# A change to a kernel

A Trainium2 kernel in raw Bass. Each change is traced through the code before it is run; then its result is given, and at the end why.

## The inputs

The reference program's inputs, by name, type and shape:

~~~text
r_dense_features: float32 [2048, 128]
ids: int32 [2048, 26]
tbl_0: float32 [125000, 128]
tbl_1: float32 [12500, 128]
tbl_2: float32 [1000, 128]
tbl_3: float32 [1250, 128]
tbl_4: float32 [1000, 128]
tbl_5: float32 [1000, 128]
tbl_6: float32 [1000, 128]
tbl_7: float32 [12500, 128]
tbl_8: float32 [1250, 128]
tbl_9: float32 [12500, 128]
tbl_10: float32 [1000, 128]
tbl_11: float32 [12500, 128]
tbl_12: float32 [1250, 128]
tbl_13: float32 [1250, 128]
tbl_14: float32 [12500, 128]
tbl_15: float32 [1250, 128]
tbl_16: float32 [1250, 128]
tbl_17: float32 [1250, 128]
tbl_18: float32 [1250, 128]
tbl_19: float32 [12500, 128]
tbl_20: float32 [12500, 128]
tbl_21: float32 [12500, 128]
tbl_22: float32 [1250, 128]
tbl_23: float32 [1000, 128]
tbl_24: float32 [1000, 128]
tbl_25: float32 [1000, 128]
W_top1: float32 [607, 512]
b_top1: float32 [512]
W_top2: float32 [512, 256]
b_top2: float32 [256]
W_top3: float32 [256, 1]
~~~

## The kernel

This version passes the check below. Lines that stand in the diff are not repeated here, as marked.

~~~python
import concourse.bass as bass
from concourse import mybir
from contextlib import ExitStack
BATCH = 2048
# ... lines 5 to 48 stand in the diff
    f32r = mybir.dt.float32r
    i32 = mybir.dt.int32
    ALU = mybir.AluOpType
    RELU = mybir.ActivationFunctionType.Relu
    ctx = ExitStack()
# ... lines 54 to 107 stand in the diff
        dense_stored = sem("dense_stored")
# ... lines 109 to 157 stand in the diff
                sp.dma_start(w1_sb[0:n, 1 + c, :], w1[2 * P + at:2 * P + at + n, :]).then_inc(weights_loaded, 16)
            sp.dma_start(w2_sb[:], w2.rearrange("(c p) n -> p c n", p=P)).then_inc(weights_loaded, 16)
# ... lines 160 to 473 stand in the diff
    from concourse.bass_utils import run_bass_kernel_spmd
    def pair_row(i, j):
        a, b = sorted((ORDER[i], ORDER[j]))
        return P + a * (F - 1) - a * (a - 1) // 2 + b - a - 1
    w1_rows = list(range(P)) + list(range(P + PAIRS, P + PAIRS + P))
    w1_rows += [pair_row(i, j) for i in range(F) for j in range(i + 1, F)]
    ids = np.asarray(inputs["ids"])
    arrays = {
        "dense": np.asarray(inputs["r_dense_features"]),
        "ids_tiles": ids.reshape(BATCH // P, P, NUM_TABLES),
        "ids_rows": ids.T[list(LOOKED_UP)],
        "w1": np.asarray(inputs["W_top1"])[w1_rows],
        "b1": np.asarray(inputs["b_top1"]).reshape(H1C, P).T,
        "w2": np.asarray(inputs["W_top2"]),
        "b2": np.asarray(inputs["b_top2"]).reshape(H2C, P).T,
        "w3": np.asarray(inputs["W_top3"]).reshape(H2C, P).T,
        "identity": np.eye(P, dtype=np.float32),
        "row_numbers": np.arange(ROWS, dtype=np.float32).reshape(KP, KT),
# ... lines 492 to 504 stand in the diff
~~~

## The check

Each version is built for the chip and then run in the instruction-level simulator with its race detector on. The run must end, and the outputs must be finite and agree with the reference within bounds. A version can fail by a data race, a semaphore race, a deadlock, NaN or inf, wrong values, a read of memory that it has not written, or a refusal by the build. The simulator fills memory that was never written with NaN and refuses most reads of bytes that still belong to an earlier tile. The race detector takes semaphore waits and drains, with what follows from them, as order. Queue order serves between TensorE's matmuls and transposes, except in the row-tile case below; on another engine it does not order a compute instruction's write after an earlier compute instruction's read, whatever the distance. It also counts as data races, when nothing orders them, two engines on one PSUM bank and 32-partition quadrant, reads included; two matmuls from different row tiles of one tiling mode into one bank and quadrant; and two Pool instructions in which different Q7 cores both read or both write the same 16 partitions, the cores being counted from each operand's start partition. A wait on an engine's compute instruction covers its earlier compute instructions. Most reads of SBUF or PSUM bytes last written under another tensor's name are refused, padding included.

## Change 1, to the kernel above

~~~diff
--- before.py
+++ after.py
@@ -5,44 +5,39 @@
 P = 128
 NUM_TABLES = 26
 F = NUM_TABLES + 1
-PAIRS = F * (F - 1) // 2
-LOOKED_UP = (2, 4, 5, 6, 10, 23)
+FM = F - 1
+PAIRS = F * FM // 2
+LOOKED_UP = (2, 4, 5, 6, 10, 23, 24)
 GATHERED = tuple(f for f in range(NUM_TABLES) if f not in LOOKED_UP)
 ORDER = (0,) + tuple(1 + f for f in GATHERED + LOOKED_UP)
 X = len(LOOKED_UP)
-NG = len(GATHERED)
-NT = 1 + NG
+NT = 1 + len(GATHERED)
 ROWS = 1000
 KT = 8
 KP = ROWS // KT
+B = 32
 TILES = 4
 GROUPS = BATCH // (P * TILES)
+ALL_TILES = GROUPS * TILES
 GS = P * TILES
-XC = X // 2
+QUADS = P // 4
 PAIR_SAMPLES = 2 * P
+CHUNKS = ((0, 1, 2, 3), (4, 5, 6))
+HALF = 2
 TB = 4
-NB = -(-NT // TB)
+NB = NT // TB
 QB = 4
-GB = P // (4 * QB)
-FS = 32
+GB = QUADS // QB
+ZC = [(c, min(P, PAIRS - c)) for c in range(0, PAIRS, P)]
+PAIR_AT = [sum(FM - k for k in range(i)) for i in range(F)]
 H1, H2 = 512, 256
 H1C, H2C = H1 // P, H2 // P
-ZC = [(c, min(P, PAIRS - c)) for c in range(0, PAIRS, P)]
-CB = [list(range(i, min(i + TB, F - 1))) for i in range(0, F - 1, TB)]
-USE_D = len(CB)
-USE_L1 = USE_D + len(ZC)
-USE_L2 = USE_L1 + H1C
-USE_L3 = USE_L2 + H2C
+USE_L2 = H1C
+USE_L3 = H1C + H2C
 USES = USE_L3 + 1
-PAIR_AT = [sum(F - 1 - k for k in range(i)) for i in range(F)]
-def same_bank_before(use):
-    bank = mlp_bank(use)
-    u = use - 1
-    while (mlp_bank(u) if u >= 0 else mlp_bank(u + USES)) != bank:
-        u -= 1
-    return u
-def mlp_bank(use):
-    return use % 2
+assert NT % TB == 0 and NB % 2 == 1 and sum(len(c) for c in CHUNKS) == X
+def counts(value):
+    return not isinstance(value, int) or value > 0
 def dlrm_kernel(nc, dense, ids_tiles, ids_rows, gathered_tables, looked_up_tables, w1, b1, w2, b2, w3,
                 identity_c, row_numbers_c, out):
     f32 = mybir.dt.float32
@@ -54,54 +49,56 @@
     with ctx:
         def sb(name, shape, dt=f32):
             return ctx.enter_context(nc.sbuf_tensor(name, shape, dt))
+        def bank(name):
+            return ctx.enter_context(nc.psum_tensor(name, [P, 512], f32))
         def sem(name):
             return ctx.enter_context(nc.semaphore(name))
         identity = sb("identity", [P, P])
         row_numbers = sb("row_numbers", [KP, KT])
         indices = sb("indices", [P, TILES, NUM_TABLES], i32)
-        ids_of_chunk = sb("ids_of_chunk", [P, XC * PAIR_SAMPLES], i32)
+        ids = [sb(f"ids{h}", [P, HALF, PAIR_SAMPLES], i32) for h in range(2)]
         rows = sb("rows", [P, 2, NT, P])
         table_hi = sb("table_hi", [KP, X, KT * P], f32r)
         table_lo = sb("table_lo", [KP, X, KT * P], f32r)
-        onehot = sb("onehot", [KP, KT, XC * PAIR_SAMPLES], f32r)
-        rows_t = sb("rows_t", [P, TILES, P, FS])
-        dots = sb("dots", [P, P, F])
-        dense_t = sb("dense_t", [P, 2, 4, P])
-        pairs = sb("pairs", [P, 4, H1])
+        onehot = sb("onehot", [KP, 2, KT, PAIR_SAMPLES], f32r)
+        rows_t = sb("rows_t", [P, TILES, QUADS, 4, B])
+        dots = sb("dots", [P, QUADS, FM])
+        turned = sb("turned", [P, FM, B])
+        pairs = sb("pairs", [P, PAIRS])
         pairs_t = sb("pairs_t", [P, len(ZC), GS])
+        dense_t = sb("dense_t", [P, 2, GS])
+        h1_t = sb("h1_t", [P, H1C, GS])
+        h2_t = sb("h2_t", [P, H2C, GS])
         w1_sb = sb("w1_sb", [P, 1 + len(ZC), H1])
         w2_sb = sb("w2_sb", [P, H1C, H2])
         w3_sb = sb("w3_sb", [P, H2C])
         b1_sb = sb("b1_sb", [P, H1C])
         b2_sb = sb("b2_sb", [P, H2C])
-        y_sb = sb("y_sb", [1, GS])
-        h1_t = pairs
-        h2_t = pairs_t
-        w1_dense2 = pairs_t[:, 0, :]
-        STAGED = 3
-        staged = [dots[:, :, :].rearrange("p q f -> p (q f)")[0:KP, s * KT * P:(s + 1) * KT * P]
-                  for s in range(STAGED)]
-        def bank(name):
-            return ctx.enter_context(nc.psum_tensor(name, [P, 512], f32))
+        y_sb = h2_t[0:1, 0, :]
+        w1_dense2 = pairs_t[:, 2, :]
+        staged = [h1_t[0:KP, 0:2, :].rearrange("p c n -> p (c n)"),
+                  h1_t[0:KP, 2:4, :].rearrange("p c n -> p (c n)"),
+                  pairs_t[0:KP, 0:2, :].rearrange("p c n -> p (c n)")]
+        STAGED = len(staged)
         transpose_banks = [bank(f"transpose_bank{i}") for i in range(2)]
         lookup_banks = [bank(f"lookup_bank{i}") for i in range(2)]
         dots_banks = [bank(f"dots_bank{i}") for i in range(2)]
-        mlp_banks = [bank(f"mlp_bank{i}") for i in range(2)]
+        layer_banks = [bank(f"layer_bank{i}") for i in range(2)]
         identity_loaded = sem("identity_loaded")
         numbers_loaded = sem("numbers_loaded")
         weights_loaded = sem("weights_loaded")
         table_staged = [sem(f"table_staged{s}") for s in range(STAGED)]
         hi_made = sem("hi_made")
         lo_made = sem("lo_made")
-        padding_cleared = sem("padding_cleared")
+        memory_cleared = sem("memory_cleared")
         dense_weights_summed = sem("dense_weights_summed")
         indices_loaded = [sem(f"indices_loaded{t}") for t in range(TILES)]
-        ids_loaded = sem("ids_loaded")
+        ids_loaded = [sem(f"ids_loaded{h}") for h in range(2)]
         dense_loaded = [sem(f"dense_loaded{s}") for s in range(2)]
+        gathers_begun = sem("gathers_begun")
         gathered = [[sem(f"gathered{s}_{b}") for b in range(NB)] for s in range(2)]
-        gathers_begun = sem("gathers_begun")
         onehot_made = sem("onehot_made")
-        lookup_done = sem("lookup_done")
+        looked_up = sem("looked_up")
         lookup_stored = sem("lookup_stored")
         transposed = sem("transposed")
         transposed_stored = sem("transposed_stored")
@@ -109,49 +106,75 @@
         dots_done = sem("dots_done")
         dots_stored_act = sem("dots_stored_act")
         dots_stored_dve = sem("dots_stored_dve")
-        mlp_done = sem("mlp_done")
-        mlp_stored = sem("mlp_stored")
+        dots_turned = sem("dots_turned")
+        pairs_packed = sem("pairs_packed")
+        pairs_transposed = sem("pairs_transposed")
+        pairs_t_stored = sem("pairs_t_stored")
+        layer_done = sem("layer_done")
+        layer_stored = sem("layer_stored")
         out_stored = sem("out_stored")
-        def tile_of(g, t):
-            return g * TILES + t
-        def chunk_end(tile):
-            return (tile + 1) * XC
-        def rows_t_of(tile_slot):
-            return rows_t[:, tile_slot, :, :].rearrange("p s f -> p f s")
+        def looked_up_before(g, t, k=0):
+            return (g * 2 + t // 2) * X + (len(CHUNKS[0]) if t % 2 else 0) + k
+        def lookup_slot(t, k):
+            return looked_up_before(0, t, k) % 2
+        def after(g, t):
+            return (g, t + 1) if t + 1 < TILES else (g + 1, 0)
+        FIRST_STEPS = [(0, 0), (0, 1), (0, 2)]
+        LAST = (GROUPS - 1, TILES - 1)
         block = ctx.enter_context(nc.Block())
         @block.sync
         def _(sp):
-            def load_tile(g, t, first):
-                tile = tile_of(g, t)
-                s = t % 2
-                if not first:
+            def load_indices(g, t):
+                tile = g * TILES + t
+                if counts(tile - 3):
                     sp.wait_ge(transposed, (tile - 3) * NB)
                 sp.dma_start(indices[:, t, :], ids_tiles[bass.ds(tile, 1), :, :].rearrange("a p f -> p (a f)")
                              ).then_inc(indices_loaded[t], 16)
-                if not (first and t < 2):
+            def load_dense(g, t):
+                tile = g * TILES + t
+                if counts(tile - 1):
                     sp.wait_ge(transposed, (tile - 1) * NB)
-                sp.dma_start(rows[:, s, 0, :], dense[bass.ds(tile * P, P), :]).then_inc(dense_loaded[s], 16)
-                if not (first and t == 0):
-                    sp.wait_ge(onehot_made, tile)
-                sp.dma_start(
-                    ids_of_chunk[:, :].rearrange("p (x n) -> p x n", x=XC),
-                    ids_rows[s * XC:(s + 1) * XC, bass.ds(g * GS + (t // 2) * PAIR_SAMPLES, PAIR_SAMPLES)]
-                    .partition_broadcast(P)).then_inc(ids_loaded, 16)
+                sp.dma_start(rows[:, t % 2, 0, :], dense[bass.ds(tile * P, P), :]
+                             ).then_inc(dense_loaded[t % 2], 16)
+            def load_ids(g, t, h):
+                tables = CHUNKS[t % 2][h * HALF:(h + 1) * HALF]
+                before = looked_up_before(g, t)
+                made = before if h else before - len(CHUNKS[(t + 1) % 2]) + HALF
+                if counts(made):
+                    sp.wait_ge(onehot_made, made)
+                sp.dma_start(ids[h][:, 0:len(tables), :],
+                             ids_rows[tables[0]:tables[-1] + 1,
+                                      bass.ds(g * GS + (t // 2) * PAIR_SAMPLES, PAIR_SAMPLES)]
+                             .partition_broadcast(P)).then_inc(ids_loaded[h], 16)
+            def load_tile(g, t):
+                load_indices(g, t)
+                load_ids(g, t, 0)
+                load_ids(g, t, 1)
+                load_dense(g, t)
             def stage_table(x):
+                s = x % STAGED
                 if x >= STAGED:
                     sp.wait_ge(lo_made, x - STAGED + 1)
                 full = KP // 16 * 16
                 src = looked_up_tables[x].rearrange("(p k) d -> p (k d)", k=KT)
-                sp.dma_start(staged[x % STAGED][0:full, :], src[0:full, :]).then_inc(table_staged[x % STAGED], 16)
-                sp.dma_start(staged[x % STAGED][full:KP, :], src[full:KP, :]).then_inc(table_staged[x % STAGED], 16)
-            load_tile(0, 0, True)
+                sp.dma_start(staged[s][0:full, :], src[0:full, :]).then_inc(table_staged[s], 16)
+                sp.dma_start(staged[s][full:KP, :], src[full:KP, :]).then_inc(table_staged[s], 16)
+            load_indices(0, 0)
+            stage_table(0)
+            load_ids(0, 0, 0)
             sp.dma_start(row_numbers[:], row_numbers_c).then_inc(numbers_loaded, 16)
-            for x in range(STAGED):
-                stage_table(x)
+            stage_table(1)
             sp.dma_start(identity[:], identity_c).then_inc(identity_loaded, 16)
-            for x in range(STAGED, X):
-                stage_table(x)
-            load_tile(0, 1, True)
+            load_dense(0, 0)
+            stage_table(2)
+            load_ids(0, 0, 1)
+            stage_table(3)
+            stage_table(4)
+            load_indices(0, 1)
+            stage_table(5)
+            stage_table(6)
+            load_ids(0, 1, 0)
+            load_dense(0, 1)
             sp.dma_start(w1_sb[:, 0, :], w1[0:P, :]).then_inc(weights_loaded, 16)
             sp.dma_start(w1_dense2, w1[P:2 * P, :]).then_inc(weights_loaded, 16)
             for c, (at, n) in enumerate(ZC):
@@ -160,314 +183,371 @@
             sp.dma_start(w3_sb[:], w3).then_inc(weights_loaded, 16)
             sp.dma_start(b1_sb[:], b1).then_inc(weights_loaded, 16)
             sp.dma_start(b2_sb[:], b2).then_inc(weights_loaded, 16)
-            for t in range(2, TILES):
-                load_tile(0, t, True)
+            load_indices(0, 2)
+            load_ids(0, 1, 1)
+            load_ids(0, 2, 0)
+            load_ids(0, 2, 1)
+            load_dense(0, 2)
+            load_tile(0, 3)
             with sp.Fori(1, GROUPS) as g:
                 for t in range(TILES):
-                    load_tile(g, t, False)
+                    load_tile(g, t)
         WEIGHT_LOADS = 2 + len(ZC) + 4
         @block.gpsimd
         def _(pool):
-            def gather_tile(g, t, first):
-                tile = tile_of(g, t)
-                s = t % 2
+            def gather_tile(g, t):
+                tile = g * TILES + t
                 pool.wait_ge(indices_loaded[t], (g + 1) * 16)
-                if not (first and t < 2):
+                if counts(tile - 1):
                     pool.wait_ge(transposed, (tile - 1) * NB)
                 pool.sem_inc(gathers_begun, 1)
                 for n, f in enumerate(GATHERED):
                     nc.gpsimd.indirect_dma_start(
-                        rows[:, s, 1 + n, :], None, gathered_tables[n],
-                        bass.IndirectOffsetOnAxis(indices[:, t, f:f + 1], 0)).then_inc(gathered[s][(1 + n) // TB], 16)
+                        rows[:, t % 2, 1 + n, :], None, gathered_tables[n],
+                        bass.IndirectOffsetOnAxis(indices[:, t, f:f + 1], 0)
+                    ).then_inc(gathered[t % 2][(1 + n) // TB], 16)
             for t in range(TILES):
-                gather_tile(0, t, True)
+                gather_tile(0, t)
             with pool.Fori(1, GROUPS) as g:
                 for t in range(TILES):
-                    gather_tile(g, t, False)
+                    gather_tile(g, t)
         @block.tensor
         def _(pe):
-            def look_up(g, t):
-                tile = tile_of(g, t)
-                pe.wait_ge(onehot_made, tile + 1)
-                for c in range(XC):
-                    x = (t % 2) * XC + c
-                    u = t * XC + c
-                    if not (isinstance(g, int) and g == 0 and u < 2):
-                        pe.wait_ge(lookup_stored, tile * XC + c - 1)
-                    into = lookup_banks[u % 2][:, 0:PAIR_SAMPLES]
-                    ids = onehot[:, :, c * PAIR_SAMPLES:(c + 1) * PAIR_SAMPLES]
-                    for k in range(KT):
-                        for half in (table_hi, table_lo):
-                            last = nc.tensor.matmul(into, half[:, x, k * P:(k + 1) * P], ids[:, k, :],
-                                                    start=(k == 0 and half is table_hi),
-                                                    stop=(k == KT - 1 and half is table_lo))
-                    last.then_inc(lookup_done, 1)
-            def transpose_rows(g, t):
-                tile = tile_of(g, t)
-                s = t % 2
-                pe.wait_ge(dense_loaded[s], (g * 2 + t // 2 + 1) * 16)
-                for b in range(NB):
-                    features = range(b * TB, min(NT, (b + 1) * TB))
-                    pe.wait_ge(gathered[s][b], (g * 2 + t // 2 + 1) * 16 * (len(features) - (b == 0)))
-                    u = t * NB + b
-                    if not (isinstance(g, int) and g == 0 and u < 2):
-                        pe.wait_ge(transposed_stored, tile * NB + b - 1)
-                    for i, f in enumerate(features):
-                        last = nc.tensor.transpose(transpose_banks[u % 2][:, i * P:(i + 1) * P],
-                                                   rows[:, s, f, :], identity[:])
-                    last.then_inc(transposed, 1)
-            def dot_products(g, t, first=False):
-                tile = tile_of(g, t)
+            def transpose_pairs(g, t, step):
+                tile = g * TILES + t
+                pe.wait_ge(pairs_packed, tile + 1)
+                pe.wait_ge(transposed_stored, step * NB - 1)
+                for c, (at, n) in enumerate(ZC):
+                    last = nc.tensor.transpose(transpose_banks[0][0:n, c * P:(c + 1) * P],
+                                               pairs[:, at:at + n], identity[:])
+                last.then_inc(pairs_transposed, 1)
+            def transpose_features(g, t, b):
+                tile = g * TILES + t
+                features = range(b * TB, (b + 1) * TB)
+                if b == 0:
+                    pe.wait_ge(dense_loaded[t % 2], (g * 2 + t // 2 + 1) * 16)
+                    if counts(tile):
+                        pe.wait_ge(transposed_stored, tile * NB)
+                elif b == 1:
+                    if counts(tile - 1):
+                        pe.wait_ge(pairs_t_stored, tile - 1)
+                else:
+                    pe.wait_ge(transposed_stored, tile * NB + b - 1)
+                pe.wait_ge(gathered[t % 2][b], (g * 2 + t // 2 + 1) * 16 * (TB - (b == 0)))
+                into = transpose_banks[(b + 1) % 2]
+                for i, f in enumerate(features):
+                    last = nc.tensor.transpose(into[:, i * P:(i + 1) * P], rows[:, t % 2, f, :], identity[:])
+                last.then_inc(transposed, 1)
+            def look_up(g, t, k):
+                x = CHUNKS[t % 2][k]
+                before = looked_up_before(g, t, k)
+                pe.wait_ge(onehot_made, before + 1)
+                if counts(before - 1):
+                    pe.wait_ge(lookup_stored, before - 1)
+                s = lookup_slot(t, k)
+                for n in range(KT):
+                    for half in (table_hi, table_lo):
+                        last = nc.tensor.matmul(lookup_banks[s][:, 0:PAIR_SAMPLES],
+                                                half[:, x, n * P:(n + 1) * P], onehot[:, s, n, :],
+                                                start=(n == 0 and half is table_hi),
+                                                stop=(n == KT - 1 and half is table_lo))
+                last.then_inc(looked_up, 1)
+            def dot_products(g, t):
+                tile = g * TILES + t
                 pe.wait_ge(transposed_stored, (tile + 1) * NB)
-                pe.wait_ge(lookup_stored, (tile - t % 2 + 2) * XC)
-                quads = rows_t[:, t, :, :].rearrange("p (q j) f -> p q j f", j=4)
+                pe.wait_ge(lookup_stored, (g * 2 + t // 2 + 1) * X)
                 for i in range(GB):
-                    if not (first and i < 2):
+                    if counts(tile * GB + i - 1):
                         pe.wait_ge(dots_stored_act, tile * GB + i - 1)
                         pe.wait_ge(dots_stored_dve, tile * GB + i - 1)
                     for b in range(QB):
-                        quad = quads[:, i * QB + b, :, :]
-                        last = nc.tensor.matmul(dots_banks[i % 2][:, b * 4 * F:(b + 1) * 4 * F],
-                                                quad.rearrange("p j f -> p (j f)"), quad[:, :, 0:F],
-                                                start=True, stop=True)
+                        quad = rows_t[:, t, i * QB + b, :, :]
+                        last = nc.tensor.matmul(dots_banks[i % 2][0:3 * B + FM, b * 4 * FM:(b + 1) * 4 * FM],
+                                                quad.rearrange("p j f -> p (j f)")[:, 1:1 + 3 * B + FM],
+                                                quad[:, :, 0:FM], start=True, stop=True)
                     last.then_inc(dots_done, 1)
-            def claim(g, use):
-                before = same_bank_before(use)
-                if before >= 0:
-                    pe.wait_ge(mlp_stored, g * USES + before + 1)
-                return mlp_banks[mlp_bank(use)]
-            def stage_c(g):
-                pe.wait_ge(dots_stored_act, (g + 1) * TILES * GB)
-                pe.wait_ge(dots_stored_dve, (g + 1) * TILES * GB)
-                for n, features in enumerate(CB):
-                    into = claim(g, n)
-                    for k, i in enumerate(features):
-                        last = nc.tensor.transpose(into[:, k * P:(k + 1) * P], dots[:, :, i], identity[:])
-                    last.then_inc(mlp_done, 1)
-            def stage_d(g):
-                pe.wait_ge(mlp_stored, g * USES + USE_D)
-                for c, (at, n) in enumerate(ZC):
-                    into = claim(g, USE_D + c)
-                    for j in range(4):
-                        last = nc.tensor.transpose(into[0:n, j * P:(j + 1) * P], pairs[:, j, at:at + n],
-                                                   identity[:])
-                    last.then_inc(mlp_done, 1)
-            def layer_1(g):
-                pe.wait_ge(mlp_stored, g * USES + USE_L1)
-                pe.wait_ge(dense_stored, (g + 1) * TILES)
-                for m in range(H1C):
-                    into = claim(g, USE_L1 + m)
-                    nc.tensor.matmul(into[:], w1_sb[:, 0, m * P:(m + 1) * P],
-                                     dense_t[:, bass.ds(g % 2, 1), :, :].rearrange("p g j q -> p (g j q)"),
+            def step(g, t, look_ups=True):
+                ahead = range(len(CHUNKS[(t + 1) % 2])) if look_ups else ()
+                transpose_features(g, t, 0)
+                transpose_features(g, t, 1)
+                for k, batches in enumerate(((2, 3), (4,), (), ())):
+                    if k in ahead:
+                        look_up(*after(g, t), k)
+                    for b in batches:
+                        transpose_features(g, t, b)
+            def layer_1(g, outputs, at=0, n=GS, banks_used=0):
+                for m in outputs:
+                    use = g * USES + banks_used + m
+                    if m >= 2 or banks_used:
+                        pe.wait_ge(layer_stored, use - 1)
+                    into = layer_banks[(banks_used + m) % 2][:, 0:n]
+                    nc.tensor.matmul(into, w1_sb[:, 0, m * P:(m + 1) * P],
+                                     dense_t[:, bass.ds(g % 2, 1), at:at + n].rearrange("p g s -> p (g s)"),
                                      start=True, stop=False)
-                    for c, (_, n) in enumerate(ZC):
-                        last = nc.tensor.matmul(into[:], w1_sb[0:n, 1 + c, m * P:(m + 1) * P],
-                                                pairs_t[0:n, c, :], start=False, stop=(c == len(ZC) - 1))
-                    last.then_inc(mlp_done, 1)
-            def layer_2(g):
-                pe.wait_ge(mlp_stored, g * USES + USE_L2)
+                    for c, (_, k) in enumerate(ZC):
+                        last = nc.tensor.matmul(into, w1_sb[0:k, 1 + c, m * P:(m + 1) * P],
+                                                pairs_t[0:k, c, at:at + n], start=False,
+                                                stop=(c == len(ZC) - 1))
+                    last.then_inc(layer_done, 1)
+            def layer_2(g, at=0, n=GS, banks_used=0):
+                pe.wait_ge(layer_stored, g * USES + banks_used + USE_L2)
                 for m in range(H2C):
-                    into = claim(g, USE_L2 + m)
+                    into = layer_banks[(banks_used + USE_L2 + m) % 2][:, 0:n]
                     for c in range(H1C):
-                        last = nc.tensor.matmul(into[:], w2_sb[:, c, m * P:(m + 1) * P], h1_t[:, c, :],
+                        last = nc.tensor.matmul(into, w2_sb[:, c, m * P:(m + 1) * P], h1_t[:, c, at:at + n],
                                                 start=(c == 0), stop=(c == H1C - 1))
-                    last.then_inc(mlp_done, 1)
-            def layer_3(g):
-                pe.wait_ge(mlp_stored, g * USES + USE_L3)
-                into = claim(g, USE_L3)
+                    last.then_inc(layer_done, 1)
+            def layer_3(g, at=0, n=GS, banks_used=0):
+                pe.wait_ge(layer_stored, g * USES + banks_used + USE_L3)
+                into = layer_banks[(banks_used + USE_L3) % 2]
                 for c in range(H2C):
-                    last = nc.tensor.matmul(into[0:1, :], w3_sb[:, c:c + 1], h2_t[:, c, :],
+                    last = nc.tensor.matmul(into[0:1, 0:n], w3_sb[:, c:c + 1], h2_t[:, c, at:at + n],
                                             start=(c == 0), stop=(c == H2C - 1))
-                last.then_inc(mlp_done, 1)
+                last.then_inc(layer_done, 1)
+            for k in range(len(CHUNKS[0])):
+                pe.wait_ge(lo_made, k + 1)
+                look_up(0, 0, k)
+                if k == 0:
+                    pe.wait_ge(identity_loaded, 16)
             pe.wait_ge(lo_made, X)
-            pe.wait_ge(hi_made, X)
-            pe.wait_ge(identity_loaded, 16)
-            pe.wait_ge(padding_cleared, 1)
+            step(0, 0)
+            pe.wait_ge(memory_cleared, 2)
+            dot_products(0, 0)
+            step(0, 1)
+            transpose_pairs(0, 0, 2)
+            dot_products(0, 1)
+            step(0, 2)
+            pe.wait_ge(weights_loaded, WEIGHT_LOADS * 16)
             pe.wait_ge(dense_weights_summed, 1)
-            pe.wait_ge(weights_loaded, WEIGHT_LOADS * 16)
-            for t in range(TILES):
-                look_up(0, t)
-                transpose_rows(0, t)
-                if t > 0:
-                    dot_products(0, t - 1, first=(t == 1))
-            with pe.Fori(1, GROUPS) as g:
-                look_up(g, 0)
-                transpose_rows(g, 0)
-                dot_products(g - 1, 3)
-                look_up(g, 1)
-                stage_c(g - 1)
-                transpose_rows(g, 1)
-                dot_products(g, 0)
-                stage_d(g - 1)
-                look_up(g, 2)
-                layer_1(g - 1)
-                transpose_rows(g, 2)
-                dot_products(g, 1)
-                layer_2(g - 1)
-                look_up(g, 3)
-                layer_3(g - 1)
-                transpose_rows(g, 3)
+            with pe.Fori(0, GROUPS - 1) as g:
+                T = g * TILES
+                transpose_pairs(g, 1, T + 3)
                 dot_products(g, 2)
-                pe.wait_ge(mlp_stored, g * USES)
-            dot_products(GROUPS - 1, 3)
-            stage_c(GROUPS - 1)
-            stage_d(GROUPS - 1)
-            layer_1(GROUPS - 1)
-            layer_2(GROUPS - 1)
-            layer_3(GROUPS - 1)
+                step(g, 3)
+                transpose_pairs(g, 2, T + 4)
+                dot_products(g, 3)
+                step(g + 1, 0)
+                transpose_pairs(g, 3, T + 5)
+                dot_products(g + 1, 0)
+                pe.wait_ge(pairs_t_stored, T + 4)
+                pe.wait_ge(dense_stored, T + 4)
+                layer_1(g, (0, 1))
+                step(g + 1, 1)
+                layer_1(g, (2, 3))
+                transpose_pairs(g + 1, 0, T + 6)
+                dot_products(g + 1, 1)
+                layer_2(g)
+                step(g + 1, 2)
+                layer_3(g)
+                pe.wait_ge(layer_stored, (g + 1) * USES)
+            g, t = LAST
+            transpose_pairs(g, 1, ALL_TILES - 1)
+            dot_products(g, 2)
+            step(g, t, look_ups=False)
+            dot_products(g, t)
+            transpose_pairs(g, 2, ALL_TILES)
+            pe.wait_ge(pairs_t_stored, ALL_TILES - 1)
+            pe.wait_ge(dense_stored, ALL_TILES)
+            LAST_SAMPLES = (0, GS)
+            transpose_banks.reverse()
+            transpose_pairs(g, 3, ALL_TILES)
+            transpose_banks.reverse()
+            pe.wait_ge(pairs_t_stored, ALL_TILES)
+            layer_1(g, range(H1C))
+            layer_2(g)
+            layer_3(g)
         ACT_BLOCKS = (0, 1, 2)
         DVE_BLOCKS = (3,)
         def dots_block(i, j):
-            return dots_banks[i % 2][32 * j:32 * j + 32, 0:QB * 4 * F].rearrange(
-                "p (b j f) -> p b j f", j=4, f=F)[:, :, j, :]
+            return dots_banks[i % 2][B * j:B * j + FM, 0:QB * 4 * FM].rearrange(
+                "p (b j f) -> p b j f", j=4, f=FM)[:, :, j, :]
         @block.scalar
         def _(act):
-            def store_look_ups(g, t):
-                tile = tile_of(g, t)
-                for c in range(XC):
-                    u = t * XC + c
-                    f = NT + (t % 2) * XC + c
-                    act.wait_ge(lookup_done, tile * XC + c + 1)
-                    pair = rows_t[:, t - t % 2:t - t % 2 + 2, :, :]
-                    nc.scalar.copy(pair[:, :, :, f],
-                                   lookup_banks[u % 2][:, 0:PAIR_SAMPLES].rearrange("p (a s) -> p a s", a=2)
-                                   ).then_inc(lookup_stored, 1)
-            def store_transposed(g, t):
-                tile = tile_of(g, t)
-                for b in range(NB):
-                    n = min(NT, (b + 1) * TB) - b * TB
-                    into = transpose_banks[(t * NB + b) % 2]
-                    act.wait_ge(transposed, tile * NB + b + 1)
-                    if b == 0:
-                        nc.scalar.copy(
-                            dense_t[:, bass.ds(g % 2, 1), :, t * 32:(t + 1) * 32].rearrange("p g j q -> p q (g j)"),
-                            into[:, 0:P].rearrange("p (q j) -> p q j", j=4)).then_inc(dense_stored, 1)
-                    nc.scalar.copy(rows_t_of(t)[:, b * TB:b * TB + n, :],
-                                   into[:, 0:n * P].rearrange("p (f s) -> p f s", f=n)
-                                   ).then_inc(transposed_stored, 1)
+            def store_look_up(g, t, k):
+                s = lookup_slot(t, k)
+                act.wait_ge(looked_up, looked_up_before(g, t, k) + 1)
+                pair = rows_t[:, t - t % 2:t - t % 2 + 2, :, :, NT + CHUNKS[t % 2][k]]
+                nc.scalar.copy(pair.rearrange("p a q j -> p a j q"),
+                               lookup_banks[s][:, 0:PAIR_SAMPLES].rearrange("p (a j q) -> p a j q", a=2, j=4)
+                               ).then_inc(lookup_stored, 1)
+            def store_features(g, t, b):
+                into = transpose_banks[(b + 1) % 2]
+                act.wait_ge(transposed, (g * TILES + t) * NB + b + 1)
+                if b == 0:
+                    nc.scalar.copy(dense_t[:, bass.ds(g % 2, 1), t * P:(t + 1) * P].rearrange("p g s -> p (g s)"),
+                                   into[:, 0:P]).then_inc(dense_stored, 1)
+                nc.scalar.copy(rows_t[:, t, :, :, b * TB:(b + 1) * TB].rearrange("p q j f -> p f j q"),
+                               into[:, :].rearrange("p (f j q) -> p f j q", f=TB, j=4)
+                               ).then_inc(transposed_stored, 1)
+            def step(g, t, look_ups=True):
+                ahead = range(len(CHUNKS[(t + 1) % 2])) if look_ups else ()
+                store_features(g, t, 0)
+                store_features(g, t, 1)
+                for k, batches in enumerate(((2, 3), (4,), (), ())):
+                    if k in ahead:
+                        store_look_up(*after(g, t), k)
+                    for b in batches:
+                        store_features(g, t, b)
             def store_dots(g, t):
-                tile = tile_of(g, t)
+                tile = g * TILES + t
+                if counts(tile):
+                    act.wait_ge(dots_turned, tile)
                 for i in range(GB):
                     act.wait_ge(dots_done, tile * GB + i + 1)
-                    q = t * 32 + i * QB
                     for j in ACT_BLOCKS:
-                        last = nc.scalar.copy(dots[32 * j:32 * j + 32, q:q + QB, :], dots_block(i, j))
+                        last = nc.scalar.copy(dots[B * j:B * j + FM, i * QB:(i + 1) * QB, :], dots_block(i, j))
                     last.then_inc(dots_stored_act, 1)
-            def store_layer_1(g):
-                for m in range(H1C):
-                    act.wait_ge(mlp_done, g * USES + USE_L1 + m + 1)
-                    nc.scalar.activation(h1_t[:, m, :], mlp_banks[mlp_bank(USE_L1 + m)][:], RELU,
-                                         bias=b1_sb[:, m:m + 1]).then_inc(mlp_stored, 1)
-            def store_layer_2(g):
+            def store_layer_1(g, outputs, at=0, n=GS, banks_used=0):
+                for m in outputs:
+                    act.wait_ge(layer_done, g * USES + banks_used + m + 1)
+                    nc.scalar.activation(h1_t[:, m, at:at + n], layer_banks[(banks_used + m) % 2][:, 0:n], RELU,
+                                         bias=b1_sb[:, m:m + 1]).then_inc(layer_stored, 1)
+            def store_layer_2(g, at=0, n=GS, banks_used=0):
                 for m in range(H2C):
-                    act.wait_ge(mlp_done, g * USES + USE_L2 + m + 1)
-                    nc.scalar.activation(h2_t[:, m, :], mlp_banks[mlp_bank(USE_L2 + m)][:], RELU,
-                                         bias=b2_sb[:, m:m + 1]).then_inc(mlp_stored, 1)
-            def store_layer_3(g):
-                act.wait_ge(mlp_done, g * USES + USES)
-                nc.scalar.copy(y_sb[0:1, :].rearrange("p (q j) -> p j q", j=4),
-                               mlp_banks[mlp_bank(USE_L3)][0:1, :].rearrange("p (j q) -> p j q", j=4)
-                               ).then_inc(mlp_stored, 1)
-                act.wait_ge(mlp_stored, g * USES + USES)
-                act.dma_start(out[0:1, bass.ds(g * GS, GS)], y_sb[:]).then_inc(out_stored, 16)
+                    act.wait_ge(layer_done, g * USES + banks_used + USE_L2 + m + 1)
+                    nc.scalar.activation(h2_t[:, m, at:at + n],
+                                         layer_banks[(banks_used + USE_L2 + m) % 2][:, 0:n], RELU,
+                                         bias=b2_sb[:, m:m + 1]).then_inc(layer_stored, 1)
+            def store_layer_3(g, at=0, n=GS, banks_used=0):
+                act.wait_ge(layer_done, g * USES + banks_used + USES)
+                nc.scalar.copy(y_sb[:, at:at + n], layer_banks[(banks_used + USE_L3) % 2][0:1, 0:n]
+                               ).then_inc(layer_stored, 1)
+                act.wait_ge(layer_stored, g * USES + banks_used + USES)
+                act.dma_start(out[0:1, bass.ds(g * GS + at, n)], y_sb[:, at:at + n]).then_inc(out_stored, 16)
             for x in range(X):
                 act.wait_ge(table_staged[x % STAGED], (x // STAGED + 1) * 32)
                 nc.scalar.copy(table_hi[:, x, :], staged[x % STAGED]).then_inc(hi_made, 1)
+            for k in range(len(CHUNKS[0])):
+                store_look_up(0, 0, k)
+            step(0, 0)
+            act.wait_ge(memory_cleared, 2)
+            store_dots(0, 0)
+            step(0, 1)
+            store_dots(0, 1)
+            step(0, 2)
             act.wait_ge(weights_loaded, WEIGHT_LOADS * 16)
-            for t in range(TILES):
-                store_look_ups(0, t)
-                store_transposed(0, t)
-                if t > 0:
-                    store_dots(0, t - 1)
-            with act.Fori(1, GROUPS) as g:
-                store_look_ups(g, 0)
-                store_transposed(g, 0)
-                store_dots(g - 1, 3)
-                store_look_ups(g, 1)
-                store_transposed(g, 1)
-                store_dots(g, 0)
-                store_look_ups(g, 2)
-                store_layer_1(g - 1)
-                store_transposed(g, 2)
-                store_dots(g, 1)
-                store_layer_2(g - 1)
-                store_look_ups(g, 3)
-                store_layer_3(g - 1)
-                store_transposed(g, 3)
+            with act.Fori(0, GROUPS - 1) as g:
                 store_dots(g, 2)
-                act.wait_ge(out_stored, g * 16)
-            store_dots(GROUPS - 1, 3)
-            store_layer_1(GROUPS - 1)
-            store_layer_2(GROUPS - 1)
-            store_layer_3(GROUPS - 1)
+                step(g, 3)
+                store_dots(g, 3)
+                step(g + 1, 0)
+                store_dots(g + 1, 0)
+                store_layer_1(g, (0, 1))
+                step(g + 1, 1)
+                store_layer_1(g, (2, 3))
+                store_dots(g + 1, 1)
+                store_layer_2(g)
+                step(g + 1, 2)
+                store_layer_3(g)
+                act.wait_ge(out_stored, (g + 1) * 16)
+            g, t = LAST
+            store_dots(g, 2)
+            step(g, t, look_ups=False)
+            store_dots(g, t)
+            store_layer_1(g, range(H1C))
+            store_layer_2(g)
+            store_layer_3(g)
             act.wait_ge(out_stored, GROUPS * 16)
         @block.vector
         def _(dve):
-            def start_onehot(g, t, first=False):
-                tile = tile_of(g, t)
-                dve.wait_ge(ids_loaded, (tile + 1) * 16)
-                if not first:
-                    dve.wait_ge(lookup_done, tile * XC)
-            def make_onehot(k):
-                return nc.vector.tensor_scalar(onehot[:, k, :], ids_of_chunk[0:KP, :],
-                                               row_numbers[:, k:k + 1], None, ALU.is_equal)
+            def start_onehot(g, t, k):
+                h = k // HALF
+                before = looked_up_before(g, t, k)
+                dve.wait_ge(ids_loaded[h], (g * TILES + t + 1) * 16)
+                if counts(before - 1):
+                    dve.wait_ge(looked_up, before - 1)
+            def make_onehot(t, k, n):
+                return nc.vector.tensor_scalar(onehot[:, lookup_slot(t, k), n, :],
+                                               ids[k // HALF][0:KP, k % HALF, :],
+                                               row_numbers[:, n:n + 1], None, ALU.is_equal)
+            def whole_onehot(g, t, k):
+                start_onehot(g, t, k)
+                for n in range(KT):
+                    last = make_onehot(t, k, n)
+                last.then_inc(onehot_made, 1)
             def store_dots(g, t, i):
-                tile = tile_of(g, t)
+                tile = g * TILES + t
                 dve.wait_ge(dots_done, tile * GB + i + 1)
-                q = t * 32 + i * QB
                 for j in DVE_BLOCKS:
-                    last = nc.vector.tensor_copy(dots[32 * j:32 * j + 32, q:q + QB, :], dots_block(i, j))
+                    last = nc.vector.tensor_copy(dots[B * j:B * j + FM, i * QB:(i + 1) * QB, :], dots_block(i, j))
                 last.then_inc(dots_stored_dve, 1)
-            def step(g, t, dots_of, first=False):
-                start_onehot(g, t, first)
-                AHEAD = 2
-                for k in range(AHEAD):
-                    make_onehot(k)
+            def pack_pairs(g, t):
+                tile = g * TILES + t
+                dve.wait_ge(dots_stored_act, (tile + 1) * GB)
+                dve.wait_ge(dots_stored_dve, (tile + 1) * GB)
+                nc.vector.transpose(turned[:, :, :], dots[:, :, :].rearrange("p q i -> p i q")
+                                    ).then_inc(dots_turned, 1)
+                dve.wait_ge(dots_turned, tile + 1)
+                if counts(tile):
+                    dve.wait_ge(pairs_transposed, tile)
+                for i in range(FM):
+                    last = nc.vector.tensor_copy(pairs[:, PAIR_AT[i]:PAIR_AT[i + 1]], turned[:, i, i:FM])
+                last.then_inc(pairs_packed, 1)
+            def store_pairs_t(g, t, banks=transpose_banks):
+                tile = g * TILES + t
+                dve.wait_ge(pairs_transposed, tile + 1)
+                for c in range(0, len(ZC), 2):
+                    n = ZC[c][1]
+                    cs = min(2, len(ZC) - c)
+                    last = nc.vector.tensor_copy(
+                        pairs_t[0:n, c:c + cs, t * P:(t + 1) * P],
+                        banks[0][0:n, c * P:(c + cs) * P].rearrange("p (c s) -> p c s", c=cs))
+                last.then_inc(pairs_t_stored, 1)
+            def step(g, t, dots_of, look_ups=True):
+                ahead = after(g, t)
+                if look_ups:
+                    start_onehot(*ahead, 0)
                 for i in range(GB):
-                    if dots_of is not None:
-                        store_dots(*dots_of, i)
-                    if i + AHEAD < KT:
-                        last = make_onehot(i + AHEAD)
-                last.then_inc(onehot_made, 1)
-            def store_stage_c(g):
-                for n, features in enumerate(CB):
-                    dve.wait_ge(mlp_done, g * USES + n + 1)
-                    into = mlp_banks[mlp_bank(n)]
-                    for k, i in enumerate(features):
-                        after = into[:, k * P:(k + 1) * P].rearrange("p (j f) -> p j f", j=4)[:, :, i + 1:F]
-                        last = nc.vector.tensor_copy(pairs[:, :, PAIR_AT[i]:PAIR_AT[i + 1]], after)
-                    last.then_inc(mlp_stored, 1)
-            def store_stage_d(g):
-                for c, (_, n) in enumerate(ZC):
-                    dve.wait_ge(mlp_done, g * USES + USE_D + c + 1)
-                    nc.vector.tensor_copy(pairs_t[0:n, c, :], mlp_banks[mlp_bank(USE_D + c)][0:n, :]
-                                          ).then_inc(mlp_stored, 1)
-            nc.vector.memset(rows_t[:, :, :, F:FS], 0.0).then_inc(padding_cleared, 1)
-            for x in range(X):
+                    store_dots(*dots_of, i)
+                    if look_ups:
+                        if i == GB // 2:
+                            start_onehot(*ahead, 1)
+                        for n in range(2):
+                            j = (2 * i + n) % KT
+                            last = make_onehot(ahead[1], (2 * i + n) // KT, j)
+                            if j == KT - 1:
+                                last.then_inc(onehot_made, 1)
+                pack_pairs(*dots_of)
+                if look_ups:
+                    for k in range(2, len(CHUNKS[(t + 1) % 2])):
+                        whole_onehot(*ahead, k)
+            nc.vector.memset(dots[:], 0.0).then_inc(memory_cleared, 1)
+            nc.vector.memset(rows_t[:, :, :, :, F:B], 0.0).then_inc(memory_cleared, 1)
+            dve.wait_ge(numbers_loaded, 16)
+            def make_lo(x):
                 dve.wait_ge(table_staged[x % STAGED], (x // STAGED + 1) * 32)
                 dve.wait_ge(hi_made, x + 1)
                 nc.vector.tensor_tensor(table_lo[:, x, :], staged[x % STAGED], table_hi[:, x, :].bitcast(f32),
                                         ALU.subtract).then_inc(lo_made, 1)
-            dve.wait_ge(numbers_loaded, 16)
-            step(0, 0, None, first=True)
+            for x in range(X):
+                make_lo(x)
+                if x < len(CHUNKS[0]):
+                    whole_onehot(0, 0, x)
+            for k in range(len(CHUNKS[1])):
+                whole_onehot(0, 1, k)
             dve.wait_ge(weights_loaded, WEIGHT_LOADS * 16)
             nc.vector.tensor_tensor(w1_sb[:, 0, :], w1_sb[:, 0, :], w1_dense2, ALU.add
                                     ).then_inc(dense_weights_summed, 1)
-            step(0, 1, None)
-            step(0, 2, (0, 0))
-            step(0, 3, (0, 1))
-            with dve.Fori(1, GROUPS) as g:
-                step(g, 0, (g - 1, 2))
-                step(g, 1, (g - 1, 3))
-                store_stage_c(g - 1)
-                step(g, 2, (g, 0))
-                store_stage_d(g - 1)
-                step(g, 3, (g, 1))
-            for t in (2, 3):
-                for i in range(GB):
-                    store_dots(GROUPS - 1, t, i)
-            store_stage_c(GROUPS - 1)
-            store_stage_d(GROUPS - 1)
+            step(0, 1, (0, 0))
+            store_pairs_t(0, 0)
+            step(0, 2, (0, 1))
+            with dve.Fori(0, GROUPS - 1) as g:
+                store_pairs_t(g, 1)
+                step(g, 3, (g, 2))
+                store_pairs_t(g, 2)
+                step(g + 1, 0, (g, 3))
+                store_pairs_t(g, 3)
+                step(g + 1, 1, (g + 1, 0))
+                store_pairs_t(g + 1, 0)
+                step(g + 1, 2, (g + 1, 1))
+            g, t = LAST
+            store_pairs_t(g, 1)
+            step(g, t, (g, 2), look_ups=False)
+            for i in range(GB):
+                store_dots(g, t, i)
+            store_pairs_t(g, 2)
+            pack_pairs(g, t)
+            store_pairs_t(g, t, banks=transpose_banks[::-1])
 def kernel(**inputs):
     import numpy as np
     import concourse.bacc as bacc
@@ -492,13 +572,13 @@
     }
     for f in range(NUM_TABLES):
         arrays[f"tbl_{f}"] = np.asarray(inputs[f"tbl_{f}"])
-    arrays = {k: np.ascontiguousarray(a) for k, a in arrays.items()}
+    arrays = {f"in_{k}": np.ascontiguousarray(a) for k, a in arrays.items()}
     nc = bacc.Bacc("TRN2", target_bir_lowering=False, num_devices=1)
-    ap = {k: nc.dram_tensor(f"in_{k}", a.shape, mybir.dt.from_np(a.dtype), kind="ExternalInput").ap()
+    ap = {k[3:]: nc.dram_tensor(k, a.shape, mybir.dt.from_np(a.dtype), kind="ExternalInput").ap()
           for k, a in arrays.items()}
     out = nc.dram_tensor("out", [1, BATCH], mybir.dt.float32, kind="ExternalOutput").ap()
     dlrm_kernel(nc, ap["dense"], ap["ids_tiles"], ap["ids_rows"], [ap[f"tbl_{f}"] for f in GATHERED],
                 [ap[f"tbl_{f}"] for f in LOOKED_UP], ap["w1"], ap["b1"], ap["w2"], ap["b2"], ap["w3"],
                 ap["identity"], ap["row_numbers"], out)
-    result = run_bass_kernel_spmd(nc, [{f"in_{k}": a for k, a in arrays.items()}], core_ids=[0])
+    result = run_bass_kernel_spmd(nc, [arrays], core_ids=[0])
     return result.results[0]["out"].reshape(BATCH, 1)
~~~

### Trace

1. The diff, hunk by hunk.
 - Constants: seven looked-up tables, NT=20, NB=5, CHUNKS of 4 and 3, GB=8, ZC=(0,128),(128,128),(256,95), USES=7.
 - Buffers: `ids` in two halves, `onehot` in two slots, `rows_t` as [P,4,32,4,32]; new `turned` and smaller `dots`, `pairs`; `y_sb`, `w1_dense2` and `staged` alias `h2_t`, `pairs_t`, `h1_t`.
 - Semaphores: `memory_cleared`, `dots_turned`, `pairs_packed`, `pairs_transposed`, `pairs_t_stored`, `layer_*` replace `mlp_*`.
 - SP: split loads, new opening order.
 - Pool: same gathers, guards by `counts`.
 - PE: pair transposes share transpose bank 0; look-ups run one tile ahead; layers are interleaved.
 - ACT and DVE: matching stores, a DVE transpose, packing.
 - Host: names only.

2. Space. Large buffers in bytes per partition: rows 20480, tables 57344, onehot 16384, ids 4096, rows_t 65536, dots and turned 6656, pairs 1404, pairs_t 6144, dense_t 4096, h1_t 8192, h2_t 4096, w1 8192, w2 4096, small ones 992. The sum is 207708, against about 208 KiB usable. Eight PSUM banks are used. It fits.

3. Do the dot products land where they are read? `quad...[:, 1:1 + 3 * B + FM]` gives 122 stationary columns, so output partition 32j+r is feature r+1. Columns b·104+j·26+i are feature i; 4·104=416 fits a bank. `dots_block` reads partitions 32j to 32j+25. The stationary includes features 27..31, written by the memset before `pe.wait_ge(memory_cleared, 2)`. The DVE transpose works in 32×32 blocks, so turned[32j+q, i, r] = dots[32j+r, q, i]. Rows 26..31 of each quadrant are memset. With the store's `(f j q)` split, sample = 32j+q, which is the partition of `pairs`. `turned[:, i, i:FM]` has 26-i values, PAIR_AT[26]=351, and features r+1>i match `pair_row`. The order agrees, and `dense_t` and the output are in natural order too.

4. Does transpose bank 0 survive being shared? Batches use bank (b+1)%2, that is 1,0,1,0,1. `transpose_pairs` waits `step * NB - 1`: with step=2 that is 9, the store of batch 3 of the second step, bank 0's last reader. In step(0,2), batch 1 waits `pairs_t_stored` for tile-1=1, after pair tile 0 was copied. Tile 1 has no such wait, but no pairs have been transposed by then, and batch 0 waited `transposed_stored` 5. A middle case, tile 4: pairs of tile 2 are the third, and the wait is 3. Batches 2 to 4 wait for the store two batches back. At the end, pairs of tile 15 go to bank 1 after the list is reversed; the wait is only 79, while batch 4's store is number 80. `dot_products(g, t)` earlier on PE already waited 80. DVE reads `transpose_banks[::-1]`, bank 1, and the list has been reversed back.

5. Can the opening deadlock? `stage_table(6)` needs lo_made 4. `make_lo(3)` stands behind `whole_onehot(0, 0, 2)`, which needs looked_up 1; PE reaches that with lo_made 1 and onehot_made 1, without an ACT store. `whole_onehot(0, 0, 3)` needs looked_up 2, and look-up 1 has `counts(0)` false. ACT then finishes all seven hi copies before it stores look-ups; lo 4, 5, 6 depend only on staging, and `load_ids(0, 0, 1)` is issued ahead of table 3. For tile 1, k=2 waits looked_up 5, from step(0,0). That needs gathers and dense of tile 0, issued early, and ids half 1, which SP loads after onehot_made 4. It closes.

6. Can a later step cycle? In DVE step(0,1,(0,0)), the first one-hot waits looked_up 6 and the second 7; both come from PE step(0,0), before `dot_products(0, 0)`. k=2 and 3 wait 8 and 9, from PE step(0,1), and packing precedes them, so `transpose_pairs(0, 0, 2)` can proceed. Ids for tile 2 wait onehot_made 6 and 7, exactly the readers of the two halves. In the loop `layer_1` waits `pairs_t_stored` T+4, whose source transpose `(g, 3, T + 5)` is earlier on PE. At the end pack(14) waits pairs_transposed 14, and PE step 15 waits pairs_t_stored 14, which DVE supplies first. ACT's order follows PE's.

7. Same-engine write after read on DVE. Is `turned` overwritten by the next transpose while old copies read it? `store_pairs_t` for the earlier tile waits `pairs_transposed`, whose PE instruction waited `pairs_packed`, covering the copies. The last tile also has `store_pairs_t(g, 2)` before `pack_pairs(g, t)`. `dots` is rewritten by DVE after its own `dots_turned` wait, by ACT after `act.wait_ge(dots_turned, tile)`. `pairs` is guarded by `pairs_transposed`. The one-hot slots follow `looked_up` two uses back. The initial memset is ordered through PE's wait.

8. Aliases. `w1_dense2` in `pairs_t` chunk 2 is read by the DVE add, then rewritten by `store_pairs_t(0, 0)`. That write follows pairs_transposed 1, after pairs_packed 1, a later DVE instruction than the add. Staged tables in `h1_t` and chunks 0, 1 are last read by lo copies, all before PE's `lo_made` X. `y_sb` overwrites `h2_t` after `layer_done` of layer 3; the next layer-2 store follows `out_stored` (g+1)·16. All are views of one tensor, so the names agree.

9. Group overlap. `store_pairs_t(g + 1, 0)` could overwrite columns layer 1 reads; its pair transpose is issued on PE after `layer_1(g, (2, 3))`, and the wait covers earlier PE work. `dense_t` alternates by g%2. Layer banks: uses 4, 5, 6 take banks 0, 1, 0, and the loop's end waits (g+1)·7 before use 0 returns. Uses 2 and 3 wait use-1.

10. PSUM sharing and DMA counts. ACT reads quadrants 0..2 of a dots bank and DVE quadrant 3; the Trainium skill's PSUM page says different quadrants of one bank do not collide. PE writes the other bank, after both store counts. Gather batches count 3,4,4,4,4 and `TB - (b == 0)` matches. Weight loads are 9, as in `WEIGHT_LOADS`. On shared semaphores the skill's DMA page warns about two transfers in flight; each reuse of `ids_loaded`, `table_staged` and `dense_loaded` waits for the earlier consumer, and weights wait for their full total.

11. Legality. The DVE transpose takes a strided fp32 view and writes 26 blocks of 32; every dimension is a multiple of 32 per block. The Trainium skill does not say that a strided input is refused. Matmul outputs stay in one bank.

12. No fault follows from the lines. The riskiest new access is the last pair transpose into bank 1, with a wait one short by itself, closed by `dot_products`' wait on `(tile + 1) * NB`. The forecast is a pass, with some doubt over the strided DVE transpose.

Verdict before the run: it passes the check (chance of passing: 84 in 100).

### Result

The version passed the check.

## Why change 1 passed

A near version deadlocked:

~~~text
DeadlockException: Deadlock detected!
simulate(): machine quiescent with 27 timeline(s) still parked — deadlock:
  core 0 I-2145: parked on SemWait { wait: SyncWait { sync_type: semaphore, id: 133, ant_name: Some("transposed_stored"), wait_mode: sem_ge_imm, wait_value: Some(80), wait_reg: None }, receive_overhead_ns: 12 }
  core 0 I-2870: parked on SemWait { wait: SyncWait { sync_type: semaphore, id: 135, ant_name: Some("dots_done"), wait_mode: sem_ge_imm, wait_value: Some(121), wait_reg: None }, receive_overhead_ns: 8 }
[cut]
~~~

From that version to this one:

~~~diff
--- before.py
+++ after.py
@@ -271,7 +271,8 @@
                 transpose_features(g, t, 0)
                 transpose_features(g, t, 1)
-                for k in ahead:
-                    look_up(*after(g, t), k)
-                    for b in {0: (2, 3), 1: (4,)}.get(k, ()):
+                for k, batches in enumerate(((2, 3), (4,), (), ())):
+                    if k in ahead:
+                        look_up(*after(g, t), k)
+                    for b in batches:
                         transpose_features(g, t, b)
             def layer_1(g, outputs, at=0, n=GS, banks_used=0):
@@ -383,7 +384,8 @@
                 store_features(g, t, 0)
                 store_features(g, t, 1)
-                for k in ahead:
-                    store_look_up(*after(g, t), k)
-                    for b in {0: (2, 3), 1: (4,)}.get(k, ()):
+                for k, batches in enumerate(((2, 3), (4,), (), ())):
+                    if k in ahead:
+                        store_look_up(*after(g, t), k)
+                    for b in batches:
                         store_features(g, t, b)
             def store_dots(g, t):
~~~

The easiest place to break is the drained last tile, called on PE and ACT as `step(g, t, look_ups=False)`. There `ahead` is `()`, yet batches 2, 3 and 4 must still be transposed and stored. `for k, batches in enumerate(((2, 3), (4,), (), ())):` makes four trips whatever `ahead` holds. `if k in ahead` skips only the look-up, and `for b in batches` still runs. The last tile then adds five to `transposed_stored`, giving 16·5 = 80.

The near version drove the batches from `for k in ahead:`. With `()` it made no trip, so only batches 0 and 1 ran, on both engines: 15·5 + 2 = 77. The message shows a wait on `transposed_stored` for 80. This is `pe.wait_ge(transposed_stored, (tile + 1) * NB)` at tile 15, the only printed wait of that value. The wait on `dots_done` for 121 = 15·8 + 1 is the first dots block of tile 15, wanted by ACT or DVE, which follows from PE standing still.

Steps with look-ups were unharmed: both chunks have k = 0 and 1, so `(2, 3)` and `(4,)` were reached. The deciding rule comes from the code and the message: a wait needs enough increments issued to meet it.

The trace in hindsight. The forecast was right, but the trace never tested the deciding place. Step 4 used "already waited 80" as a closing line without counting whether `step(g, t, look_ups=False)` supplies 80; the `enumerate` loop does. Step 6 checked the tail's pair waits and passed over the same loop.

Step 5 is false in "lo 4, 5, 6 depend only on staging": `make_lo` also has `dve.wait_ge(hi_made, x + 1)`, and lo 4 stands behind `whole_onehot(0, 0, 3)`, which waits for `looked_up` 2. Both are met, so the finding stands.

The result settles step 11's doubt for the build and the simulator: the strided DVE transpose is accepted and gives right values there. A run on the chip is not run.

To carry over. When a flag empties the look-ahead range of a pipelined step, check that work sharing that loop still runs, and count the drained step's increments against the last wait (here 80, where 77 would hang).
